# A change to a kernel

A Trainium2 kernel in raw Bass. Each change is traced through the code before it is run; then its result is given, and at the end why.

## The inputs

From the reference program:

~~~python
kernel_name = 'mk_gps_d1_gnn_r32_1e6ff2'
~~~

The reference program's inputs, by name, type and shape:

~~~text
x: float32 [3125, 256]
src: int32 [53125]
dst: int32 [53125]
edge_attr_64: float32 [53125, 64]
L0_gnn_u: float32 [64, 128]
L0_gnn_W1: float32 [448, 512]
L0_gnn_b1: float32 [512]
L0_gnn_W2: float32 [512, 256]
L0_gnn_b2: float32 [256]
L0_mix_Wqkv: float32 [768, 256]
L0_mix_bqkv: float32 [768]
L0_mix_Wproj: float32 [256, 256]
L0_mix_bproj: float32 [256]
L0_mix_temperature: float32 [1, 8, 1, 1]
L0_ffn_router_w: float32 [8, 256]
L0_ffn_w1: float32 [8, 256, 256]
L0_ffn_b1: float32 [8, 256]
L0_ffn_w2: float32 [8, 256, 256]
L0_ffn_b2: float32 [8, 256]
~~~

## The kernel

This version passes the check below. Parts that the changes do not touch are left out, as marked.

~~~python
import concourse.bass as bass
from concourse import mybir
from contextlib import ExitStack
fp32 = mybir.dt.float32
bf16 = mybir.dt.bfloat16
i32 = mybir.dt.int32
u32 = mybir.dt.uint32
ALU = mybir.AluOpType
ACT = mybir.ActivationFunctionType
AX = mybir.AxisListType
def gps_layer(nc, x, src_col, src_row, edge_attr, u_in, W1, b1, W2, b2, WqkvT, bqkv, WprojT, bproj, temperature,
              routerT, ew1, eb1, ew2, eb2, out):
    N, C = x.shape
    P = 125
    T = N // P
    EA = edge_attr.shape[1]
    ET = src_col.shape[1]
# ... lines 18 to 20 left out
    NGR = ET // G4
# ... lines 22 to 28 left out
    KC = C // 128
    H = temperature.shape[0]
    D = C // H
    E = ew1.shape[0]
    OFF = 16
    QC = OFF * D // 128
    LF = 16 + D + 1
    VE = D + 1
# ... lines 37 to 48 left out
    SC = float(D) ** 0.25
    SC2, SC4 = SC * SC, SC ** 4
    assert T == 25 and NGR == 104 and G4 * (EA + 1) <= BANK - 250
    ctx = ExitStack()
    with ctx:
        def sb(name, shape, dt=fp32):
            return ctx.enter_context(nc.sbuf_tensor(name, shape, dt))
        def sem(name):
            return ctx.enter_context(nc.semaphore(name))
# ... lines 58 to 61 left out
        x_res = sb("x_res", [P, T, C])
        src_f = sb("src_f", [128, ET])
        src_off = sb("src_off", [128, ET])
        rank = sb("rank", [128, ET])
        addr = sb("addr", [128, ET], u32)
        src_i = addr[:, :].bitcast(i32)
        spare_row = sb("spare_row", [128, 1])
        srow = sb("srow", [128, 2, CH * 128], i32)
        edges = sb("edges", [128, 2, CH, F])
        same = sb("same", [128, SR, 128])
        sums = sb("sums", [128, OR, TW])
        below = sb("below", [128, 128])
        zeros = sb("zeros", [128, 128])
        ones = sb("ones", [128, 128])
        ident = sb("ident", [128, 128])
        upper = sb("upper", [P, P])
        wqkv = sb("wqkv", [128, KC, 3 * C])
        w1x = sb("w1x", [128, KC, HID])
        w1u = sb("w1u", [128, HID])
        w1a = sb("w1a", [EA + 1, HID])
        w2s = sb("w2s", [128, MC, C])
        wproj = sb("wproj", [128, KC, C])
        wr = sb("wr", [128, KC, E])
        NBR = 4 + 2 * E
# ... lines 86 to 91 stand in the diff
        mask = sb("mask", [2 * LF, 2 * VE])
        sq_half = sb("sq_half", [128, 1])
        bias3 = sb("bias3", [3, NBR, C], bf16)
        ones3 = sb("ones3", [3, P], bf16)
        ones3w = sb("ones3w", [3, 128], bf16)
        dst_row = sb("dst_row", [P, T])
        reg_start = sb("reg_start", [128, E])
        reg_part = sb("reg_part", [128, E])
        step_row = sb("step_row", [1, NS])
        pad_rows = sb("pad_rows", [128, XF])
        pad_idx = sb("pad_idx", [128, E], u32)
        row_idx = sb("row_idx", [P, 2, T], u32)
        exp_i = sb("exp_i", [1, NS], i32)
        row_i = sb("row_i", [1, NS], i32)
        r1 = sb("r1", [128, 16500])
        r1_off = [0]
        def carve(shape, dt=fp32, parts=None, at=None):
            n = 1
            for s in shape[1:]:
                n *= s
            words = (n + 1) // 2 if dt == bf16 else n
            o = r1_off[0] if at is None else at
            if at is None:
                r1_off[0] += words
            assert o + words <= 16500, o + words
            v = r1[0:shape[0], o:o + words]
            if dt != fp32:
                v = v.bitcast(dt)
                if dt == bf16:
                    v = v[:, 0:n]
            if len(shape) == 3:
                v = v.rearrange("p (a b) -> p a b", a=shape[1])
            elif len(shape) == 4:
                v = v.rearrange("p (a b c) -> p a b c", a=shape[1], b=shape[2])
            elif len(shape) == 5:
                v = v.rearrange("p (a b c d) -> p a b c d", a=shape[1], b=shape[2], c=shape[3])
            return v
        r1_off[0] = 0
        xT_all = carve([128, KC, T * P])
        hpre = carve([128, 2, MC * P])
        after_q = r1_off[0]
        xn = carve([P, 2, C])
        vn = carve([P, 2, H, VW])
        vr = carve([P, 2, H, VW])
        first_only = r1_off[0]
        r1_off[0] = after_q
        phT = carve([128, 4, QC * P])
        yT = carve([128, (H // 2) * P])
        sqs = carve([P, 2, C])
        attn = carve([P, 2, C])
        r1_off[0] = max(first_only, r1_off[0])
        xT = carve([128, 2, KC, P])
        kdup = carve([P, 2, H, 2 * D])
        last = carve([P, 2, H, LF])
        mq = carve([128, H // 2, QC, 2 * VW])
        ml = carve([2 * LF, H // 2, 2 * VW])
        attnT = carve([128, 2, KC, P])
        ssq = carve([P, 2, H])
        nm = carve([P, 2, H])
# ... lines 151 to 156 stand in the diff
        hpre2 = carve([128, 2, MC * P])
        after_xl = r1_off[0]
        aggT = carve([EA + 1, T * P])
        cinv = carve([P, T])
        cmax = carve([P, T])
        hs = carve([128, 2, MC * P])
        x2 = carve([P, 2, C])
        xl = carve([P, 2, C])
        tokr = carve([128, 2, KC * P])
        st2 = carve([P, 2, 6])
        mv2 = carve([P, 2, 2])
        sd2 = carve([P, 2, 1])
        rs2 = carve([P, 2, 1])
        lg = carve([P, T, E])
        pr = carve([P, T, E])
        pw = carve([P, T, E])
        eq = carve([P, T, E])
        pick = carve([P, T, E])
        slot = carve([P, T, E])
        most = max(t1 - t0 for t0, t1 in BATCHES)
        tot_b = carve([128, E * most])
        cumt_b = carve([128, E * most])
        keeps = {n_: carve([128, E, n_]) for n_ in sorted({t1 - t0 for t0, t1 in BATCHES})}
# ... lines 180 to 183 left out
        both = carve([P, T, E])
# ... lines 185 to 210 left out
        phi = r2t[0:P, 0:2 * H * OFF * D].rearrange("p (u h o d) -> p u h o d", u=2, h=H, o=OFF)
        ew1_s = r2t[:, 0:NW].rearrange("p (k n) -> p k n", k=KC)
        ew2_s = r2t[:, NW:2 * NW].rearrange("p (k n) -> p k n", k=KC)
        ps = ctx.enter_context(nc.psum_tensor("ps", [128, 8 * BANK], fp32))
        def bank(b, parts=128, a=0, z=BANK):
            return ps[0:parts, b * BANK + a:b * BANK + z]
# ... lines 217 to 229 left out
        sums_ready = sem("sums_ready")
# ... lines 231 to 252 left out
        kv_ps = sem("kv_ps")
        kdup_ready = sem("kdup_ready")
        vn_ready = sem("vn_ready")
        ksq_ready = sem("ksq_ready")
        phi_ready = sem("phi_ready")
        ssq_ready = sem("ssq_ready")
        nm_ready = sem("nm_ready")
        rk2_ready = sem("rk2_ready")
        rk_ready = sem("rk_ready")
        vr_ready = sem("vr_ready")
        kn_ready = sem("kn_ready")
        last_ready = sem("last_ready")
        m_added = sem("m_added")
        m_copied = sem("m_copied")
        mT_ps = sem("mT_ps")
        mT_taken = sem("mT_taken")
        m_ready = sem("m_ready")
        hpre_stored = [sem(f"hpre_stored{h}") for h in range(2)]
        xr_ready = sem("xr_ready")
        q_ps = sem("q_ps")
        qsq_ready = sem("qsq_ready")
        qssq_ready = sem("qssq_ready")
        qnm_ready = sem("qnm_ready")
# ... lines 276 to 281 stand in the diff
        qlast_ready = sem("qlast_ready")
        NJ = H + 2
        grp_ps = [sem(f"grp_ps{j}") for j in range(2)]
        grp_ready = [sem(f"grp_ready{j}") for j in range(2)]
        y_added = sem("y_added")
        yT_ready = sem("yT_ready")
        y_ps = sem("y_ps")
        ry_ready = sem("ry_ready")
        attn_ready = sem("attn_ready")
        attnT_ps = sem("attnT_ps")
        attnT_ready = sem("attnT_ready")
        proj_ps = sem("proj_ps")
        x1_ready = sem("x1_ready")
        ew_loaded = sem("ew_loaded")
        hpre_back = [sem(f"hpre_back{h}") for h in range(2)]
        ha_ps = sem("ha_ps")
        hsum_ready = sem("hsum_ready")
        hs_ready = sem("hs_ready")
        gnn_ps = sem("gnn_ps")
        x2_ready = sem("x2_ready")
        st2_ready = sem("st2_ready")
        mv2_ready = sem("mv2_ready")
        ve2_ready = sem("ve2_ready")
# ... lines 305 to 339 left out
        def wait(eng, s, n):
            if not (isinstance(n, int) and n <= 0):
                eng.wait_ge(s, n)
# ... lines 343 to 347 left out
                eng.sem_inc(gate)
        def tiles(body, behind, between=()):
            between = dict(between)
            for t in range(T + behind):
                if t in between:
                    between[t]()
                body(t, t % 2, t // 2)
        def table_sb(k):
            w = (srow[:, 0, :].bitcast(fp32), srow[:, 1, :].bitcast(fp32), same[:, :, :].rearrange("p r c -> p (r c)"),
                 edges[:, :, :, :].rearrange("p h c f -> p (h c f)"))[k]
            return w[0:P, 0:T * TW].rearrange("p (t f) -> p t f", t=T)
        def edge_sum(j):
            return j // CH, j // CH % 2, j % CH
        def before1(t):
            return PRE + (3 * min(t, T) + 1) // 2
        def before2(t):
            return before1(T) + min(NGR - before1(T), -(-(NGR - before1(T)) * min(t, T) // (T - 1)))
        def pass1_groups(t):
            return list(range(before1(t), before1(t + 1))) if t < T else []
        def pass2_groups(t):
            return list(range(before2(t), before2(t + 1))) if t < T else []
        def dedup_at(g):
            if g < PRE:
# ... lines 371 to 377 stand in the diff
                return at_[0:P, 0:2 * FT * C].rearrange("p (a t c) -> p a t c", a=2, t=FT)
            w = 2 * FT * C
            return r2t[0:P, (g - 2) * w:(g - 1) * w].rearrange("p (a t c) -> p a t c", a=2, t=FT)
        def step_at(st, d):
            s, h, nth = st
            return s + d, (h + d) % SB, nth + (h + d) // SB
        def steps(eng, body, lo, ahead):
            n = (NS - ahead - lo) // SB
            body([(s, s % SB, s // SB) for s in range(lo)])
            with eng.Fori(0, n) as i:
                body([(i * SB + (lo + k), (lo + k) % SB, i + (lo + k) // SB) for k in range(SB)])
            body([(s, s % SB, s // SB) for s in range(lo + n * SB, NS + 2)])
        def some(st):
            return not isinstance(st[0], int) or 0 <= st[0] < NS
        def inside(t):
            return not isinstance(t, int) or 0 <= t < T
        def overlapped(v, u, h0, nh, off):
            w = v[:, u, h0:h0 + nh, off:]
            return bass.AP(w.tensor, w.offset, [w.ap[0], [2 * D, nh], [1, OFF - off], [1, D]])
        def split(t, j):
            return t * (NJ // 2) + (j // 2 + 1)
        @block.sync
        def _(sp):
            def load_rows(c):
                wait(sp, same_ready, CH * (c - 1))
                sp.dma_start(srow[:, c % 2, :], src_row[c * CH:(c + 1) * CH, :].rearrange("c p -> (c p)")
                             .rearrange("(a n) -> a n", a=1).to_broadcast([128, CH * 128])).then_inc(srow_loaded[c % 2], 16)
# ... lines 405 to 422 left out
            sp.wait_ge(dedup_ps, NGR)
            for k in range(G4):
                sp.wait_ge(added[k], 16 * NGR)
# ... lines 426 to 428 left out
            def load_hpre(t, u, k):
                if not inside(t):
# ... lines 431 to 473 left out
        def _(pool):
# ... lines 475 to 504 left out
            pool.affine_select(out=sq_half[:, :], in_=sq_half[:, :], compare_op=ALU.is_ge, fill=0.5, base=-D,
# ... lines 506 to 523 left out
            pool.memset(vn[:, :, :, D:VE], 1.0 / N).then_inc(mix_init, 1)
            pool.memset(last[:, :, :, LF - 1:LF], 1.0).then_inc(mix_init, 1)
            pool.sem_inc(mix_init)
            pool.wait_ge(tables_zeroed, 16 * G4)
            for g in range(NGR):
                if g % (CH // G4) == 0:
                    pool.wait_ge(addr_ready, g // (CH // G4) + 1)
                pool.wait_ge(sums_ready, g + 1)
# ... lines 532 to 564 left out
        def _(act):
# ... lines 566 to 577 left out
            load(temp[:, :], temperature.rearrange("(a n) -> a n", a=1).to_broadcast([P, H]))
# ... lines 579 to 583 left out
            def sums_copy(g):
                b, c0 = dedup_at(g)
                act.wait_ge(dedup_ps, g + 1)
                wait(act, added[G4 - 1], 16 * (g - OR // G4 + 2))
                r0 = g % (OR // G4) * G4
                act.activation(sums[:, r0:r0 + G4, 0:F], bank(b, 128, c0, c0 + G4 * F).rearrange("p (k f) -> p k f", k=G4),
                               ACT.Copy).then_inc(sums_ready, 1)
            act.wait_ge(tables_zeroed, 16 * G4)
            for g in range(PRE):
                sums_copy(g)
            act.wait_ge(x_loaded, 32)
            for t in range(T):
                act.activation(x_dev[:, t, :], x_res[:, t, :], ACT.Copy, accum_out=x_sum[:, t:t + 1]).then_inc(x_stats, 1)
            act.wait_ge(x_stats, T)
            act.activation(neg_mean[:, :], x_sum[:, :], ACT.Copy, scale=-1.0 / C).then_inc(x_stats, 1)
            act.wait_ge(x_stats, T + 1)
            for t in range(T):
                act.activation(x_dev[:, t, :], x_res[:, t, :], ACT.Square, bias=neg_mean[:, t:t + 1],
                               accum_out=rstd[:, t:t + 1]).then_inc(x_stats, 1)
            act.wait_ge(x_stats, 2 * T + 1)
            act.activation(rstd[:, :], rstd[:, :], ACT.Copy, scale=1.0 / C, bias=LN_EPS).then_inc(var_ready, 1)
# ... lines 605 to 609 left out
            def xT_copy(t, u):
                if not inside(t):
# ... lines 612 to 614 left out
                act.activation(xT[:, u, :, :], bank(0, 128, 0, KC * P).rearrange("p (k c) -> p k c", k=KC),
                               ACT.Copy).then_inc(xT_ready, 1)
            def pass1(t, u, k):
                if inside(t):
                    gs = pass1_groups(t)
                    sums_copy(gs[0])
                    wait(act, kv_ps, t + 1)
                    wait(act, phi_ready, t - 1)
                    act.activation(kdup[:, u, :, :].rearrange("p h (a d) -> p h a d", a=2),
                                   bank(1 + u, P, 0, C).rearrange("p (h d) -> p h d", h=H).unsqueeze(2)
                                   .to_broadcast([P, H, 2, D]), ACT.Copy).then_inc(kdup_ready, 1)
                    wait(act, m_added, t - 1)
                    act.activation(vn[:, u, :, 0:D], bank(1 + u, P, C, 2 * C).rearrange("p (h d) -> p h d", h=H),
                                   ACT.Copy, scale=1.0 / N).then_inc(vn_ready, 1)
                    act.activation(phi[:, u, :, 0, :], bank(1 + u, P, 0, C).rearrange("p (h d) -> p h d", h=H),
                                   ACT.Square).then_inc(ksq_ready, 1)
                    hold(act, xT_ready, t + 1)
                    act.activation(xT_all[:, :, bass.ds(t * P, P)], xT[:, u, :, :], ACT.Copy).then_inc(xT_kept, 1)
                    xT_copy(t + 1, 1 - u)
                    for g in gs[1:]:
                        sums_copy(g)
                    wait(act, rk2_ready, t + 1)
                    act.activation(rr[:, u, :], r2[:, u, :], ACT.Sqrt).then_inc(rk_ready, 1)
            xT_copy(0, 0)
            act.wait_ge(mix_init, 4)
            tiles(pass1, 0)
            act.wait_ge(m_added, T)
            def q_square(t, u):
                if not inside(t):
# ... lines 644 to 661 stand in the diff
                wait(act, attnT_ps, t + 1)
                act.activation(attnT[:, u, :, :], bank(7, 128, 0, KC * P).rearrange("p (k c) -> p k c", k=KC),
                               ACT.Copy).then_inc(attnT_ready, 1)
            def pass2(t, u, k):
                if inside(t):
                    for j in range(NJ):
                        rows = 2 * LF if j == H else 128
                        if j < NJ - 1:
                            wait(act, grp_ps[j % 2], split(t, j))
                            wait(act, y_added, t * (H // 2 + 1) + max(j // 2 - 1, 0))
                            act.activation(phT[0:rows, j // 2 % 2 * 2 + j % 2, :], bank(1 + j % 2, rows, 0, QC * P),
                                           ACT.Copy).then_inc(grp_ready[j % 2], 1)
                        else:
                            wait(act, grp_ps[j % 2], split(t, j))
                            wait(act, hpre_stored[u], k * 16)
                            act.activation(hpre[:, u, :], bank(1 + j % 2, 128, 0, MC * P), ACT.Copy).then_inc(grp_ready[j % 2], 1)
                            hold(act, grp_ready[j % 2], split(t, j))
                            act.dma_start(hpre_dram[bass.ds(t * 128, 128), :], hpre[:, u, :]).then_inc(hpre_stored[u], 16)
                        if j in (3, 5, 7) and len(pass2_groups(t)) > (j - 3) // 2:
                            sums_copy(pass2_groups(t)[(j - 3) // 2])
                        if j == 2:
                            q_square(t + 2, u)
                        if j == 4:
# ... lines 685 to 698 stand in the diff
                act.wait_ge(aggT_ps, b + 1)
                act.activation(aggT[0:EA, b * BPB * P:b * BPB * P + nb], bank((0, 7, 5, 6)[b % 4], EA, 0, nb),
                               ACT.Copy).then_inc(aggT_ready, 1)
            def relu(t, u):
                if not inside(t):
                    return
                wait(act, hsum_ready, t + 1)
                act.activation(hs[:, u, :], hs[:, u, :], ACT.Relu).then_inc(hs_ready, 1)
            def sd(t, u):
                if not inside(t):
                    return
                wait(act, ve2_ready, t + 1)
                act.activation(sd2[:, u, :], sd2[:, u, :], ACT.Sqrt).then_inc(sd2_ready, 1)
            def tok_copy(t, u):
                if not inside(t):
                    return
                wait(act, tok_ps, t + 1)
                wait(act, lg_ps, t - 1)
                act.activation(tokr[:, u, :], bank(5, 128, 0, KC * P), ACT.Copy).then_inc(tokr_ready, 1)
                hold(act, xl_ready, t + 1)
                act.activation(xl_all[:, bass.ds(t, 1), 0:C].rearrange("p a c -> p (a c)"), xl[:, u, :],
                               ACT.Copy).then_inc(xl_kept, 1)
            def gnn(t, u, k):
# ... lines 722 to 730 left out
            def xsT_copy(st):
# ... lines 732 to 736 left out
                act.activation(xsT[:, h % 2, :], bank(h % 2, 128, 0, C), ACT.Copy).then_inc(xsT_ready, 1)
# ... lines 738 to 765 left out
        def _(pe):
            mm = pe.matmul
            def dedup(g):
# ... lines 769 to 772 left out
                wait(pe, sums_ready, g - 1 if g < PRE else g)
# ... lines 774 to 785 left out
            for b in (3, 4, 5, 6, 7):
                mm(bank(b), lhsT=zeros[:, 0:128], rhs=zeros[:, 0:1].to_broadcast([128, BANK]), start=True, stop=False, skip_group_check=True)
            def xT_of(t, u):
                if not inside(t):
# ... lines 790 to 792 left out
                wait(pe, sums_ready, before1(t - 1) + 1 if t else PRE)
# ... lines 794 to 796 left out
            def project(dst, xt, c0, width):
                for k in range(KC):
                    mm(dst, lhsT=xt[:, k, :], rhs=wqkv[:, k, c0:c0 + width], start=(k == 0), stop=False)
                return mm(dst, lhsT=ones3[:, :], rhs=bias3[:, c0 // C:(c0 + width) // C, :].rearrange("p a c -> p (a c)"), start=False, stop=True)
            def moments(t, u, g1):
                if not inside(t):
# ... lines 803 to 806 left out
                for h in range(H):
# ... lines 808 to 811 left out
                    mm(ps[a:a + VW, (4 + h // 2) * BANK:(5 + h // 2) * BANK], lhsT=vr[:, u, h, :],
                       rhs=phi[:, u, h, :, :].rearrange("p o d -> p (o d)"), start=False, stop=False, skip_group_check=True)
                wait(pe, last_ready, t + 1)
                for g in range(H // 2):
                    m = mm(bank(3, 2 * LF, g * 2 * VE, (g + 1) * 2 * VE),
                           lhsT=last[:, u, 2 * g:2 * g + 2, :].rearrange("p h f -> p (h f)"),
                           rhs=vn[:, u, 2 * g:2 * g + 2, 0:VE], start=False, stop=False, skip_group_check=True)
                m.then_inc(m_added, 1)
            def pass1(t, u, k):
                gs = pass1_groups(t)
                if inside(t):
                    wait(pe, xT_ready, t + 1)
                    dedup(gs[0])
                    wait(pe, kn_ready, t - 1)
                    wait(pe, vn_ready, t - 1)
                    project(bank(1 + u, P), xT[:, u], C, 2 * C).then_inc(kv_ps, 1)
                    xT_of(t + 1, 1 - u)
                if t == 0:
                    pe.wait_ge(xT_ready, 2)
                    for g in gs[1:]:
                        dedup(g)
                moments(t - 1, 1 - u, gs[1] if t and len(gs) > 1 else None)
            xT_of(0, 0)
            tiles(pass1, 1)
            def queries(t, u):
# ... lines 837 to 845 stand in the diff
                pe.wait_ge(m_copied, g + 1)
                if g >= 2:
                    pe.wait_ge(mT_taken, g - 1)
                for c in range(QC):
                    m = pe.transpose(bank(1 + g % 2, 128, c * 128, (c + 1) * 128), phi_m[:, g, c * 128:(c + 1) * 128], ident[:, :])
                m.then_inc(mT_ps, 1)
            pe.wait_ge(m_copied, H // 2)
            def group(t, u, j):
                if j == 0:
                    wait(pe, qphi_ready[0], t + 1)
                if j == H // 2:
                    wait(pe, qphi_ready[1], t + 1)
                if j == H:
                    wait(pe, qlast_ready, t + 1)
                wait(pe, grp_ready[j % 2], split(t, j) - 1)
                if j < H:
                    for c in range(QC):
                        m = pe.transpose(bank(1 + j % 2, 128, c * P, (c + 1) * P),
                                         phi[:, u, j, c * 4:(c + 1) * 4, :].rearrange("p o d -> p (o d)"), ident[0:P, 0:P])
                elif j == H:
                    for g in range(H // 2):
                        m = pe.transpose(bank(1 + j % 2, 2 * LF, g * P, (g + 1) * P),
                                         last[:, u, 2 * g:2 * g + 2, :].rearrange("p h f -> p (h f)"), ident[0:P, 0:P])
# ... lines 869 to 873 left out
                m.then_inc(grp_ps[j % 2], 1)
            def outputs(t, u, i):
                if t == 0 and i == 0:
                    pe.wait_ge(m_ready, 1)
                wait(pe, grp_ready[0], split(t, 2 * i))
                if i == 0:
                    wait(pe, yT_ready, t - 1)
                def y(h):
                    a = VW * (h % 2)
                    return ps[a:a + VW, (3 + u) * BANK + (h // 2) * P:(3 + u) * BANK + (h // 2 + 1) * P]
                if i < H // 2:
                    wait(pe, grp_ready[1], split(t, 2 * i + 1))
                    for c in range(QC):
                        for a in range(2):
                            m = mm(y(2 * i + a), lhsT=mq[:, i, c, a * VW:(a + 1) * VW], rhs=phT[:, i % 2 * 2 + a, c * P:(c + 1) * P],
                                   start=(i == 0 and c == 0), stop=False, skip_group_check=True)
                else:
                    for h in range(H):
                        m = mm(y(h), lhsT=ml[:, h // 2, (h % 2) * VW:(h % 2 + 1) * VW],
                               rhs=phT[0:2 * LF, 0, (h // 2) * P:(h // 2 + 1) * P], start=False, stop=(h >= H - 2),
                               skip_group_check=True)
                m.then_inc(y_added, 1)
            def y_T(t, u):
                if not inside(t):
                    return
                wait(pe, yT_ready, t + 1)
                wait(pe, attn_ready, t)
                for g in range(H // 2):
                    m = pe.transpose(bank(5, P, g * 2 * VW, (g + 1) * 2 * VW), yT[:, g * P:(g + 1) * P], ident[:, :])
                m.then_inc(y_ps, 1)
            def attn_T(t, u):
                if not inside(t):
                    return
                wait(pe, attn_ready, t + 1)
                wait(pe, x1_ready, t)
                for k in range(KC):
                    m = pe.transpose(bank(7, 128, k * P, (k + 1) * P), attn[:, u, k * 128:(k + 1) * 128], ident[0:P, 0:P])
                m.then_inc(attnT_ps, 1)
            def proj(t, u):
                if not inside(t):
                    return
                wait(pe, attnT_ready, t + 1)
                dst = bank(7, P, 256, 256 + C)
                for k in range(KC):
                    mm(dst, lhsT=attnT[:, u, k, :], rhs=wproj[:, k, :], start=(k == 0), stop=False)
                mm(dst, lhsT=ones3[:, :], rhs=bias3[:, 3, :], start=False, stop=True).then_inc(proj_ps, 1)
            def pass2(t, u, k):
# ... lines 921 to 927 stand in the diff
                    queries(t + 2, u)
                    group(t, u, 2)
                    group(t, u, 3)
                    outputs(t, u, 0)
                    sums_of(0)
                    y_T(t - 1, 1 - u)
                    group(t, u, 4)
                    group(t, u, 5)
                    outputs(t, u, 1)
                    sums_of(1)
                    attn_T(t - 1, 1 - u)
                    group(t, u, 6)
                    group(t, u, 7)
                    outputs(t, u, 2)
                    sums_of(2)
                    proj(t - 1, 1 - u)
                    group(t, u, 8)
                    outputs(t, u, 3)
                    group(t, u, 9)
                    outputs(t, u, 4)
                else:
                    y_T(t - 1, 1 - u)
                    attn_T(t - 1, 1 - u)
                    proj(t - 1, 1 - u)
            queries(1, 1)
            tiles(pass2, 2)
            pe.wait_ge(x1_ready, T)
            pe.wait_ge(mean_ready, 1)
            for b in range(NBK):
                wait(pe, aggT_ready, b - 3)
                for t in range(b * BPB, min((b + 1) * BPB, T)):
                    m = pe.transpose(bank((0, 7, 5, 6)[b % 4], EA, t % BPB * P, (t % BPB + 1) * P), table_sb(0)[:, t, 0:EA], ident[0:P, 0:P])
                m.then_inc(aggT_ps, 1)
            pe.wait_ge(aggT_ready, NBK)
            pe.wait_ge(agg_one, 1)
            def ha(t, u):
                if not inside(t):
                    return
                wait(pe, hsum_ready, t - 1)
                for m in range(MC):
                    z = mm(bank(1 + u, 128, m * P, (m + 1) * P), lhsT=w1a[:, m * 128:(m + 1) * 128], rhs=aggT[:, bass.ds(t * P, P)],
                           start=True, stop=True)
                z.then_inc(ha_ps, 1)
            def layer2(t, u):
                if not inside(t):
# ... lines 973 to 979 left out
            def tok_T(t, u):
                if not inside(t):
# ... lines 982 to 987 left out
            def router(t, u):
                if not inside(t):
# ... lines 990 to 1063 left out
        def _(v):
            n = [0]
            def link(ins):
                n[0] += 1
                ins.then_inc(dve_step, 1)
                v.wait_ge(dve_step, n[0])
# ... lines 1070 to 1074 left out
            v.wait_ge(below_ready, 1)
            def compare(g):
                if g >= NGR:
                    return
                c, h, _ = edge_sum(g * G4)
                v.wait_ge(srow_loaded[h], 16 * (c // 2 + 1))
                wait(v, dedup_ps, g - SR // G4 + 1)
                for j in range(g * G4, (g + 1) * G4):
                    v.scalar_tensor_tensor(same[:, j % SR, :], srow[:, h, j % CH * 128:(j % CH + 1) * 128], src_f[:, j:j + 1],
                                           below[:, :], ALU.is_equal, ALU.mult, accum_out=rank[:, j:j + 1]).then_inc(same_ready, 1)
                if (g + 1) * G4 % CH == 0:
                    here = slice(c * CH, (c + 1) * CH)
                    v.wait_ge(same_ready, (c + 1) * CH)
                    link(v.scalar_tensor_tensor(rank[:, here], rank[:, here], 1.0, src_off[:, here], ALU.is_equal, ALU.mult))
                    v.tensor_scalar(addr[:, here], rank[:, here], spare_row[:, 0:1], None, ALU.add).then_inc(addr_ready, 1)
            for g in range(PRE + 2):
                compare(g)
            v.wait_ge(w_loaded, 16 * 15)
            link(v.tensor_tensor(bias_rows[:, :], bias_rows[:, :], bias_more[:, :], ALU.add))
            link(v.tensor_copy(bparts[:, 0, :], bias_rows[:, :]))
            link(v.tensor_tensor(brest[:, :], bias_rows[:, :], bparts[:, 0, :], ALU.subtract))
            link(v.tensor_copy(bparts[:, 1, :], brest[:, :]))
            link(v.tensor_tensor(brest[:, :], brest[:, :], bparts[:, 1, :], ALU.subtract))
            v.tensor_copy(bparts[:, 2, :], brest[:, :]).then_inc(bias_ready, 1)
# ... lines 1099 to 1104 stand in the diff
                if not inside(t):
                    return
                wait(v, xT_ps, t - 1)
                v.tensor_scalar(xn[:, u, :], x_res[:, bass.ds(t, 1), :].rearrange("p a c -> p (a c)"),
                                neg_mean[:, bass.ds(t, 1)], rstd[:, bass.ds(t, 1)], ALU.add, ALU.mult).then_inc(xn_ready, 1)
            def heads(ap, w):
                return ap.rearrange("p (h d) -> p h d", h=H) if w is None else ap.unsqueeze(2).to_broadcast([P, H, w])
            def keys(t, u):
                if not inside(t):
                    return
                kb = heads(bank(1 + u, P, 0, C), None)
                wait(v, ksq_ready, t + 1)
                v.tensor_reduce(ssq[:, u, :], phi[:, u, :, 0, :], AX.X, ALU.add).then_inc(ssq_ready, 1)
                wait(v, ssq_ready, t + 1)
                v.tensor_scalar(nm[:, u, :], ssq[:, u, :], EPS2, 1.0 / SC2, ALU.max, ALU.mult).then_inc(nm_ready, 1)
                wait(v, nm_ready, t + 1)
                v.reciprocal(r2[:, u, :], nm[:, u, :]).then_inc(rk2_ready, 1)
                wait(v, rk2_ready, t + 1)
                wait(v, vn_ready, t + 1)
                wait(v, m_added, t - 1)
                v.tensor_tensor(vr[:, u, :, 0:VE], vn[:, u, :, 0:VE], heads(r2[:, u, :], VE), ALU.mult).then_inc(vr_ready, 1)
                wait(v, kdup_ready, t + 1)
                v.tensor_tensor(phi[:, u, :, 1:, :], kb.unsqueeze(2).to_broadcast([P, H, OFF - 1, D]),
                                overlapped(kdup, u, 0, H, 1), ALU.mult).then_inc(phi_ready, 1)
                wait(v, rk_ready, t + 1)
                v.tensor_tensor(last[:, u, :, 16:16 + D], kb, heads(rr[:, u, :], D), ALU.mult).then_inc(kn_ready, 1)
                wait(v, kn_ready, t + 1)
                v.tensor_tensor(last[:, u, :, 0:16], last[:, u, :, 16:32], last[:, u, :, 32:48], ALU.mult).then_inc(last_ready, 1)
            def pass1(t, u, k):
                xn_of(t + 1, 1 - u)
                keys(t - 1, 1 - u)
                for g in pass1_groups(t):
                    compare(g + 2)
            xn_of(0, 0)
            v.wait_ge(mix_init, 4)
            tiles(pass1, 1)
            def xr(t, u):
                if not inside(t):
                    return
                hold(v, q_ps, t - 1)
                v.tensor_copy(xT[:, u, :, :], xT_all[:, :, bass.ds(t * P, P)]).then_inc(xr_ready, 1)
            def norm_a(t, u):
                if not inside(t):
                    return
                wait(v, qsq_ready, t + 1)
                v.tensor_reduce(ssq[:, u, :], heads(sqs[:, u, :], None), AX.X, ALU.add).then_inc(qssq_ready, 1)
                wait(v, qssq_ready, t + 1)
                v.tensor_scalar(nm[:, u, :], ssq[:, u, :], SC2, EPS2, ALU.mult, ALU.max).then_inc(qnm_ready, 1)
                wait(v, qnm_ready, t + 1)
                v.reciprocal(r2[:, u, :], nm[:, u, :]).then_inc(qinv_ready, 1)
# ... lines 1155 to 1175 stand in the diff
                    return
                wait(v, qlin_ready, t + 1)
                v.tensor_tensor(last[:, u, :, 0:16], last[:, u, :, 16:32], last[:, u, :, 32:48], ALU.mult).then_inc(qlast_ready, 1)
            def x1(t, u):
                if not inside(t):
                    return
                wait(v, proj_ps, t + 1)
                xv = x_res[:, bass.ds(t, 1), :].rearrange("p a c -> p (a c)")
                v.tensor_tensor(xv, bank(7, P, 256, 256 + C), xv, ALU.add).then_inc(x1_ready, 1)
            def yT_copy(t, u):
                if not inside(t):
                    return
                wait(v, y_added, (t + 1) * (H // 2 + 1))
                wait(v, y_ps, t)
                v.tensor_copy(yT[:, :], bank(3 + u, 128, 0, (H // 2) * P)).then_inc(yT_ready, 1)
            def normalise(t, u):
                if not inside(t):
                    return
                wait(v, y_ps, t + 1)
                yv = bank(5, P).rearrange("p (h e) -> p h e", h=H)
                v.reciprocal(ry[:, u, :], yv[:, :, D:VE].rearrange("p h e -> p (h e)")).then_inc(ry_ready, 1)
                wait(v, ry_ready, t + 1)
                wait(v, attnT_ps, t - 1)
                v.tensor_tensor(heads(attn[:, u, :], None), yv[:, :, 0:D], heads(ry[:, u, :], D), ALU.mult).then_inc(attn_ready, 1)
            def pass2(t, u, k):
# ... lines 1201 to 1209 left out
                for g in pass2_groups(t):
# ... lines 1211 to 1219 left out
            for g in range(H // 2):
                v.wait_ge(mT_ps, g + 1)
                v.tensor_scalar(mq[:, g, 0, :], bank(1 + g % 2, 128, 0, 128), sq_half[:, 0:1], None, ALU.mult)
# ... lines 1223 to 1226 left out
            v.tensor_tensor(ml.rearrange("p g (a e) -> p g a e", a=2)[:, :, :, 0:VE],
                            bank(3, 2 * LF, 0, H * VE).rearrange("p (g a e) -> p g a e", g=H // 2, a=2),
                            mask[:, :].rearrange("p (a e) -> p a e", a=2).unsqueeze(1).to_broadcast([2 * LF, H // 2, 2, VE]),
                            ALU.mult).then_inc(m_ready, 1)
# ... lines 1231 to 1243 left out
            v.tensor_tensor(acc[:, :, 0:EA], acc[:, :, 0:EA], cinv.unsqueeze(2).to_broadcast([P, T, EA]), ALU.mult).then_inc(mean_ready, 1)
            def hsum(t, u, k):
                if not inside(t):
# ... lines 1247 to 1251 left out
            def x2_of(t, u):
                if not inside(t):
# ... lines 1254 to 1264 left out
            def xl_of(t, u):
                if not inside(t):
# ... lines 1267 to 1272 left out
                v.tensor_scalar(xl[:, u, :], x2[:, u, :], mv2[:, u, 0:1], rs2[:, u, :], ALU.subtract, ALU.mult).then_inc(xl_ready, 1)
# ... lines 1274 to 1276 left out
            def lg_of(t, u):
                if not inside(t):
# ... lines 1279 to 1286 left out
            def wide(a):
                return a.unsqueeze(2).to_broadcast([P, a.shape[1], E])
# ... lines 1289 to 1293 left out
            def soften(b):
# ... lines 1295 to 1303 left out
                link(v.tensor_tensor(p_, p_, wide(r_), ALU.mult))
            def pick_one(b, m):
# ... lines 1306 to 1313 left out
                link(v.scalar_tensor_tensor(k_, rank8[:, :].unsqueeze(1).to_broadcast([P, n_, E]), float(E), eq,
                                            ALU.add, ALU.mult))
                link(v.tensor_reduce(r_, k_, AX.X, ALU.max))
                link(v.tensor_tensor(eq, k_, wide(r_), ALU.is_equal))
                if m == 0:
                    link(v.scalar_tensor_tensor(w_, eq, -2.0, p_, ALU.mult, ALU.add))
                else:
                    v.tensor_tensor(both[:, t0:t1, :], first[:, t0:t1, :], eq, ALU.add).then_inc(mask_ready, 1)
            def weights(b):
# ... lines 1323 to 1327 left out
                link(v.tensor_tensor(meta[:, :, t0:t1, 0], top[:, :, t0:t1], r_.unsqueeze(1).to_broadcast([P, 2, t1 - t0]),
                                     ALU.mult))
            def place(b):
# ... lines 1331 to 1338 left out
                link(v.tensor_tensor_scan(cumt_b[:, 0:E * n_], keep.rearrange("p e t -> p (e t)"), tot_b[:, 0:E * n_],
                                          0.0, ALU.mult, ALU.add))
# ... lines 1341 to 1343 left out
                link(v.tensor_tensor(sl, sl, carry[0:P, :].unsqueeze(1).to_broadcast([P, n_, E]), ALU.add))
# ... lines 1345 to 1348 left out
                for m in range(2):
                    link(v.tensor_tensor(pick[:, 0:n_, :], sl, (first, second)[m][:, t0:t1, :], ALU.mult))
# ... lines 1351 to 1369 left out
            link(v.tensor_tensor_scan(e_end, ones[0:1, 0:E], e_pad, 0.0, ALU.mult, ALU.add))
            link(v.tensor_tensor(past, step_row[:, :].unsqueeze(2).to_broadcast([1, NS, E]),
                                 e_end.unsqueeze(1).to_broadcast([1, NS, E]), ALU.is_ge))
            link(v.tensor_reduce(exp_f, past, AX.X, ALU.add))
            link(v.tensor_tensor(pasts, past, e_pad.unsqueeze(1).to_broadcast([1, NS, E]), ALU.mult))
            link(v.tensor_reduce(row_f, pasts, AX.X, ALU.add))
            link(v.tensor_tensor(row_f, step_row[:, :], row_f, ALU.subtract))
            link(v.scalar_tensor_tensor(row_f, exp_f, float(REG), row_f, ALU.mult, ALU.add))
            link(v.tensor_scalar(row_f, row_f, float(E * REG), None, ALU.min))
            link(v.tensor_copy(row_i[:, :], row_f))
            link(v.tensor_scalar(exp_f, exp_f, float(E - 1), float(C), ALU.min, ALU.mult))
# ... lines 1381 to 1395 left out
            def weigh(st):
# ... lines 1397 to 1401 left out
                v.tensor_scalar(ys[:, h, :], bank(6 + h % 2, 128, 0, C), xs[:, h, C:C + 1], None, ALU.mult).then_inc(ys_ready, 1)
# ... lines 1403 to 1442 left out
~~~

## The check

Each version is built for the chip and then run in the instruction-level simulator with its race detector on. The run must end, and the outputs must be finite and agree with the reference within bounds. A version can fail by a data race, a semaphore race, a deadlock, NaN or inf, wrong values, a read of memory that it has not written, or a refusal by the build. The simulator fills memory that was never written with NaN and refuses most reads of bytes that still belong to an earlier tile.

## Change 1, to the kernel above

~~~diff
--- before.py
+++ after.py
@@ -86,6 +86,7 @@
         bias_rows = sb("bias_rows", [NBR, C])
         u0 = sb("u0", [128, 1])
         temp = sb("temp", [P, H])
+        temp2 = sb("temp2", [P, H])
         x_sum = sb("x_sum", [P, T])
         neg_mean = sb("neg_mean", [P, T])
         rstd = sb("rstd", [P, T])
@@ -151,6 +152,7 @@
         r2 = carve([P, 2, H])
         rr = carve([P, 2, H])
         rq = carve([P, 2, H])
+        rq2 = carve([P, 2, H])
         ry = carve([P, 2, H])
         r1_off[0] = 0
         xl_all = carve([P, T, XF])
@@ -276,6 +278,7 @@
         qinv_ready = sem("qinv_ready")
         qroot_ready = sem("qroot_ready")
         rq_ready = sem("rq_ready")
+        rq2_ready = sem("rq2_ready")
         qdup_ready = sem("qdup_ready")
         qlin_ready = sem("qlin_ready")
         qphi_ready = [sem(f"qphi_ready{h}") for h in range(2)]
@@ -371,7 +374,9 @@
                 return g % 2, 250
             if g < before1(T):
                 return 0, 250
-            return (6, 0)[next(t for t in range(T) if g < before2(t + 1)) % 2], 0
+            return 6, 0
+        def q_home(u):
+            return bank(0, P, u * C, (u + 1) * C)
         def outputs_of(g):
             if g < 2:
                 at_ = (srow[:, :, :].rearrange("p h c -> p (h c)").bitcast(fp32), sums[:, :, :].rearrange("p r f -> p (r f)"))[g]
@@ -644,18 +649,12 @@
                     return
                 wait(act, q_ps, t + 1)
                 wait(act, qssq_ready, t - 1)
-                act.activation(sqs[:, u, :], bank((0, 6)[u], P, 0, C), ACT.Square).then_inc(qsq_ready, 1)
+                act.activation(sqs[:, u, :], q_home(u), ACT.Square).then_inc(qsq_ready, 1)
             def q_root(t, u):
                 if not inside(t):
                     return
                 wait(act, qinv_ready, t + 1)
                 act.activation(rr[:, u, :], r2[:, u, :], ACT.Sqrt).then_inc(qroot_ready, 1)
-            def q_rows(t, u):
-                if not inside(t):
-                    return
-                wait(act, qdup_ready, t + 1)
-                wait(act, grp_ps[0], (t - 2) * (NJ // 2) + (H // 2 + 1))
-                act.activation(last[:, u, :, 16:16 + D], kdup[:, u, :, 0:D], ACT.Copy).then_inc(qlin_ready, 1)
             def attn_copy(t, u):
                 if not inside(t):
                     return
@@ -685,14 +684,11 @@
                             q_root(t + 2, u)
                         if j == 5:
                             attn_copy(t - 1, 1 - u)
-                        if j == 7:
-                            q_rows(t + 2, u)
                 else:
                     attn_copy(t - 1, 1 - u)
             for t in range(2):
                 q_square(t, t)
                 q_root(t, t)
-                q_rows(t, t)
             tiles(pass2, 2)
             for b in range(NBK):
                 nb = min(BPB, T - b * BPB) * P
@@ -837,9 +833,11 @@
                 if not inside(t):
                     return
                 wait(pe, xr_ready, t + 1)
-                wait(pe, qdup_ready, t - 1)
-                wait(pe, sums_ready, before2(max(t - 2, 0)))
-                project(bank((0, 6)[u], P, 0, C), xT[:, u], 0, C).then_inc(q_ps, 1)
+                if t < 2:
+                    wait(pe, sums_ready, before1(T))
+                wait(pe, qphi_ready[1], t - 1)
+                wait(pe, qlin_ready, t - 1)
+                project(q_home(u), xT[:, u], 0, C).then_inc(q_ps, 1)
             pe.wait_ge(xT_ready, T)
             queries(0, 0)
             for g in range(H // 2):
@@ -921,7 +919,6 @@
                 if inside(t):
                     def sums_of(k):
                         if len(pass2_groups(t)) > k:
-                            wait(pe, qdup_ready, min(t + 2, T))
                             dedup(pass2_groups(t)[k])
                     group(t, u, 0)
                     group(t, u, 1)
@@ -1099,6 +1096,7 @@
             v.wait_ge(brow_ps, 1)
             v.tensor_tensor(w1a[EA:EA + 1, :], ps[EA:EA + 1, 3 * BANK:3 * BANK + HID], w1a[EA:EA + 1, :], ALU.add).then_inc(brow_read, 1)
             link(v.tensor_scalar(temp[:, :], temp[:, :], SC2, None, ALU.mult))
+            link(v.tensor_tensor(temp2[:, :], temp[:, :], temp[:, :], ALU.mult))
             v.wait_ge(std_ready, 1)
             link(v.reciprocal(rstd[:, :], rstd[:, :]))
             def xn_of(t, u):
@@ -1155,21 +1153,26 @@
             def norm_b(t, u):
                 if not inside(t):
                     return
+                qv = heads(q_home(u), None)
+                wait(v, qinv_ready, t + 1)
+                v.tensor_tensor(rq2[:, u, :], r2[:, u, :], temp2[:, :], ALU.mult).then_inc(rq2_ready, 1)
+                wait(v, rq2_ready, t + 1)
+                v.tensor_tensor(kdup[:, u, :, :].rearrange("p h (a d) -> p h a d", a=2),
+                                qv.unsqueeze(2).to_broadcast([P, H, 2, D]),
+                                rq2[:, u, :].unsqueeze(2).unsqueeze(2).to_broadcast([P, H, 2, D]), ALU.mult).then_inc(qdup_ready, 1)
                 wait(v, qroot_ready, t + 1)
                 v.tensor_tensor(rq[:, u, :], rr[:, u, :], temp[:, :], ALU.mult).then_inc(rq_ready, 1)
                 wait(v, rq_ready, t + 1)
-                v.tensor_tensor(kdup[:, u, :, :].rearrange("p h (a d) -> p h a d", a=2),
-                                heads(bank((0, 6)[u], P, 0, C), None).unsqueeze(2).to_broadcast([P, H, 2, D]),
-                                rq[:, u, :].unsqueeze(2).unsqueeze(2).to_broadcast([P, H, 2, D]), ALU.mult).then_inc(qdup_ready, 1)
+                wait(v, grp_ps[0], (t - 2) * (NJ // 2) + (H // 2 + 1))
+                v.tensor_tensor(last[:, u, :, 16:16 + D], qv, heads(rq[:, u, :], D), ALU.mult).then_inc(qlin_ready, 1)
             def products(t, u, g):
                 if not inside(t):
                     return
-                qb = kdup[:, u, :, 0:D]
                 if g == 0:
                     wait(v, qdup_ready, t + 1)
                     wait(v, grp_ps[0], (t - 2) * (NJ // 2) + (H // 2 + 1))
                 hh = slice(g * H // 2, (g + 1) * H // 2)
-                v.tensor_tensor(phi[:, u, hh], qb[:, hh].unsqueeze(2).to_broadcast([P, H // 2, OFF, D]),
+                v.tensor_tensor(phi[:, u, hh], heads(q_home(u), None)[:, hh].unsqueeze(2).to_broadcast([P, H // 2, OFF, D]),
                                 overlapped(kdup, u, g * H // 2, H // 2, 0), ALU.mult).then_inc(qphi_ready[g], 1)
             def pairs(t, u):
                 if not inside(t):
~~~

### Trace

1. The diff, hunk by hunk.
 - `temp2`: new SBUF tile [P, H].
 - `rq2`: new carve [P, 2, H] in `r1`.
 - `rq2_ready`: new semaphore.
 - `dedup_at`: pass-2 groups always use bank 6. `q_home(u)` is bank 0, columns u*C to (u+1)*C.
 - ACT: `q_square` reads `q_home(u)`. `q_rows` and its three calls go, with its waits on `qdup_ready` and `grp_ps[0]`.
 - PE `queries`: writes `q_home(u)` and has new waits on `sums_ready`, `qphi_ready[1]`, `qlin_ready`.
 - PE `sums_of`: loses its `qdup_ready` wait.
 - DVE: `temp2` is formed; `norm_b` forms `rq2`, `kdup`, `rq`, then `last`; `products` reads PSUM in place of `kdup` as its first input.

2. Shapes. `bank(7, P, 256, 256 + C)` beside 512-column banks bounds C at 256. The plain `heads` layout with `QC * P` columns, OFF = 16 and T = 25 fits C = 256, KC = 2, H = 8, D = 32, QC = 4, NJ = 10. `q_home(0)` is then columns 0 to 255 and `q_home(1)` columns 256 to 511: both inside one 2 KiB bank.

3. Space in `r1`. Taking VW = 64 and MC = 4, the widest that the 512-column uses allow: 6250 + 1000 = 7250. The first arm reaches 7250 + 512 + 1024 + 1024 = 9810; the second reaches 7250 + 2000 + 500 + 512 + 512 = 10774. Then xT 500, kdup 1024, last 784, mq 2048, ml 512, attnT 500 give 16142. `ssq`, `nm`, `r2`, `rr`, `rq`, `rq2`, `ry` add 112 words: 16254. The assert at 16500 holds. `temp2` grows SBUF by 32 bytes a partition.

4. New names. Is `temp2` written before `norm_b`? `link(v.tensor_tensor(temp2...` increments `dve_step` and waits, long before pass 2. `rq2` is written from `r2` after `qinv_ready`, then waited on by `rq2_ready` t + 1. Both are DVE only, so written before read.

5. Values. `kdup` holds q * r2 * temp², and `products` multiplies by the bare q: q_i q_j temp² r2. Formerly each factor carried rq = sqrt(r2) * temp, whose square is the same. `last` keeps one factor rq. The algebra agrees.

6. Operands. `products` has one PSUM input (`q_home`) and one SBUF input (`kdup`). The `kdup` and `last` instructions also have one PSUM tensor each. The Trainium skill, on PSUM, allows a VectorE instruction at most one tensor input there. These are within that rule.

7. Bank 6. Is a pass-2 group put on live moments or on an uncopied group? PE passes `pe.wait_ge(m_copied, H // 2)` before `tiles(pass2, 2)`, and `dedup` waits `sums_ready` g, so each bank-6 group waits for the previous copy. Bank 6 no longer holds queries, so the lost `qdup_ready` wait protected nothing that remains.

8. Bank 0 handover from pass 1. `pe.wait_ge(xT_ready, T)` and, for t < 2, `wait(pe, sums_ready, before1(T))` drain the x transposes and the groups at column 250. Closed.

9. The moved `last` write. PE reads `last` at group j = 8, whose count is split(t, 8) = 5t + 5. For tile t + 2 the wait is t*5 + 5, the same count. Tiles 0 and 1 skip it, as the counts are -5 and 0. Could this new wait in `norm_b(t + 2)` block DVE work that PE needs before group(t, 8)? Among other counts, PE needs `yT_ready` t and `attn_ready` t there. `norm_b` already waits `qroot_ready`, which ACT raises at j = 4, after y_T is issued; whether `normalise(t - 1)` stands before it is in the DVE body, left out at 1201 to 1209. No cycle is shown.

10. Same-half reuse. `queries(2)` waits `qphi_ready[1]` and `qlin_ready` at 1: tile 0's second half of products and its linear row. `kdup`'s read precedes those products, and `qphi_ready[0]`'s instruction precedes them on the in-order VectorE queue. `queries(12)` waits 11, and `queries(24)` waits 23: always tile t - 2. Bytes of one half are protected.

11. The other half. What keeps PE's write of tile t away from reads of tile t - 1? In the old code these were banks 0 and 6. Now both are bank 0, partitions 0 to 124. The Trainium skill's PSUM page says that accesses of two engines to the same bank and quadrant collide even at disjoint columns, reads by ScalarE and VectorE against each other included. The kernel itself guards this in pass 1: `wait(pe, sums_ready, before1(t - 1) + 1 if t else PRE)` precedes an x transpose whose columns 0 to 249 are disjoint from the group's columns at 250.

12. Start of pass 2. PE issues `queries(0, 0)`, the four transposes of M, then `queries(1, 1)`. Its added counts are `qphi_ready[1]` 0 and `qlin_ready` 0, which are skipped. `q_ps` 1 frees ACT to run `q_square(0)` on columns 0 to 255. `queries(1, 1)` has no `qsq_ready` wait; the remaining ones are `xr_ready` 2 and `sums_ready`. `xr(1)` holds on `q_ps` 0, so its own count does not require tile 0's reads. Nothing printed orders PE's write of columns 256 to 511 after `q_square(0)`, or after DVE's reads in `norm_b(0)` and `products(0)`.

13. ACT against DVE at the same place. ACT runs `q_square(0)`, `q_root(0)` after `qinv_ready` 1, then `q_square(1)` after `q_ps` 2. DVE's `norm_b(0)` needs the same `qinv_ready` 1 and then reads bank 0 for `kdup`. Both are freed by one event and read the same bank. Only a DVE order with `norm_a(1)` before `norm_b(0)` would separate them; that order is left out.

14. A middle trip, t = 10. PE `queries(12)` waits for products and `qlin` of tile 10. Tile 11's `products` may run once group(9, 8) is finished (count 50), which is before PE enters trip 10. So DVE may still be reading columns 256 to 511 while PE writes 0 to 255. A close could come only from `xr_ready` 13, if `xr(12)` stands after tile 11's products on the VectorE queue; the lines that place it are left out. For the start, step 12 would need `xr(1)` placed behind all of tile 0's reads.

15. Weighing. Space, operands, values and the single-half reuse close. Deadlock through the moved `grp_ps[0]` wait is possible but not shown. The strongest fault is the shared bank 0: the new waits count tile t - 2 and leave tile t - 1's reads of the same bank without a printed order, most openly between tiles 0 and 1. The forecast is a bank conflict reported as a data race, with doubt because the DVE issue order could close it.

Verdict before the run: it fails with a data race (chance of passing: 37 in 100).

### Result

The version failed with a data race.

~~~text
PsumBankConflict: PSUM bank conflict (core 0): DVE READ(ps) and the earlier PE WRITE(ps) both use PSUM bank 0, partitions 0-31, and nothing orders them: the earlier instruction is PE instruction #644 and engine DVE is only synchronized with PE instructions through #642.
Prior Instruction I-5793 :  PE Matmult out=[dt.float32@ps_set+256:[[4096, 125], [1, 256]]] in=[dt.float32@wqkv_set+768:[[1536, 128], [1, 256]], dt.float32@r1_set+11149:[[16500, 128], [1, 125]]] start_tensor_calc=False stop_tensor_calc=False tile_size=(128, 128) tile_position=(0, 0) 
Current Instruction I-11685 : DVE TensorTensor wait:S[rq2_ready]>=1 out=[dt.float32@r1_set+11274:[[16500, 125], [1, 512]]] in=[dt.float32@ps_set:[[4096, 125], [32, 8], [0, 2], [1, 32]], dt.float32@r1_set+16222:[[16500, 125], [1, 8], [0, 2], [0, 32]]] op=AluOpType.mult  update:S[qdup_ready]++1
~~~

## Trying a fix

Step 12 found it: PE #644 writes q_home(1), from column 256, while the DVE kdup read after rq2_ready 1 uses q_home(0); DVE is synchronized through #642. One consumer, norm_b, must finish bank 0 before the next projection waits on qdup_ready; later reads need SBUF.

~~~diff
--- before.py
+++ after.py
@@ -87,5 +87,4 @@
         u0 = sb("u0", [128, 1])
         temp = sb("temp", [P, H])
-        temp2 = sb("temp2", [P, H])
         x_sum = sb("x_sum", [P, T])
         neg_mean = sb("neg_mean", [P, T])
@@ -153,5 +152,4 @@
         rr = carve([P, 2, H])
         rq = carve([P, 2, H])
-        rq2 = carve([P, 2, H])
         ry = carve([P, 2, H])
         r1_off[0] = 0
@@ -279,5 +277,4 @@
         qroot_ready = sem("qroot_ready")
         rq_ready = sem("rq_ready")
-        rq2_ready = sem("rq2_ready")
         qdup_ready = sem("qdup_ready")
         qlin_ready = sem("qlin_ready")
@@ -836,6 +833,5 @@
                 if t < 2:
                     wait(pe, sums_ready, before1(T))
-                wait(pe, qphi_ready[1], t - 1)
-                wait(pe, qlin_ready, t - 1)
+                wait(pe, qdup_ready, t)
                 project(q_home(u), xT[:, u], 0, C).then_inc(q_ps, 1)
             pe.wait_ge(xT_ready, T)
@@ -1097,5 +1093,4 @@
             v.tensor_tensor(w1a[EA:EA + 1, :], ps[EA:EA + 1, 3 * BANK:3 * BANK + HID], w1a[EA:EA + 1, :], ALU.add).then_inc(brow_read, 1)
             link(v.tensor_scalar(temp[:, :], temp[:, :], SC2, None, ALU.mult))
-            link(v.tensor_tensor(temp2[:, :], temp[:, :], temp[:, :], ALU.mult))
             v.wait_ge(std_ready, 1)
             link(v.reciprocal(rstd[:, :], rstd[:, :]))
@@ -1155,15 +1150,10 @@
                     return
                 qv = heads(q_home(u), None)
-                wait(v, qinv_ready, t + 1)
-                v.tensor_tensor(rq2[:, u, :], r2[:, u, :], temp2[:, :], ALU.mult).then_inc(rq2_ready, 1)
-                wait(v, rq2_ready, t + 1)
-                v.tensor_tensor(kdup[:, u, :, :].rearrange("p h (a d) -> p h a d", a=2),
-                                qv.unsqueeze(2).to_broadcast([P, H, 2, D]),
-                                rq2[:, u, :].unsqueeze(2).unsqueeze(2).to_broadcast([P, H, 2, D]), ALU.mult).then_inc(qdup_ready, 1)
                 wait(v, qroot_ready, t + 1)
                 v.tensor_tensor(rq[:, u, :], rr[:, u, :], temp[:, :], ALU.mult).then_inc(rq_ready, 1)
                 wait(v, rq_ready, t + 1)
-                wait(v, grp_ps[0], (t - 2) * (NJ // 2) + (H // 2 + 1))
-                v.tensor_tensor(last[:, u, :, 16:16 + D], qv, heads(rq[:, u, :], D), ALU.mult).then_inc(qlin_ready, 1)
+                v.tensor_tensor(kdup[:, u, :, :].rearrange("p h (a d) -> p h a d", a=2),
+                                qv.unsqueeze(2).to_broadcast([P, H, 2, D]),
+                                rq[:, u, :].unsqueeze(2).unsqueeze(2).to_broadcast([P, H, 2, D]), ALU.mult).then_inc(qdup_ready, 1)
             def products(t, u, g):
                 if not inside(t):
@@ -1173,9 +1163,12 @@
                     wait(v, grp_ps[0], (t - 2) * (NJ // 2) + (H // 2 + 1))
                 hh = slice(g * H // 2, (g + 1) * H // 2)
-                v.tensor_tensor(phi[:, u, hh], heads(q_home(u), None)[:, hh].unsqueeze(2).to_broadcast([P, H // 2, OFF, D]),
+                v.tensor_tensor(phi[:, u, hh], kdup[:, u, hh, 0:D].unsqueeze(2).to_broadcast([P, H // 2, OFF, D]),
                                 overlapped(kdup, u, g * H // 2, H // 2, 0), ALU.mult).then_inc(qphi_ready[g], 1)
             def pairs(t, u):
                 if not inside(t):
                     return
+                wait(v, qdup_ready, t + 1)
+                wait(v, grp_ps[0], (t - 2) * (NJ // 2) + (H // 2 + 1))
+                v.tensor_copy(last[:, u, :, 16:16 + D], kdup[:, u, :, 0:D]).then_inc(qlin_ready, 1)
                 wait(v, qlin_ready, t + 1)
                 v.tensor_tensor(last[:, u, :, 0:16], last[:, u, :, 16:32], last[:, u, :, 32:48], ALU.mult).then_inc(qlast_ready, 1)
~~~

Bank 0 now passes from projection to q_square, through qsq_ready to DVE, then through qdup_ready to the next projection. Both products factors carry rq, so values agree. The linear copy waits for grp_ps[0] in pairs, where qlin_ready already implied that wait. Space shrinks. The remaining risks are the left-out VectorE order: norm_b(t) must precede norm_a(t + 1), and pairs(t) must precede the kdup rewrite in norm_b(t + 2). Both are likely. Chance of passing: 80 in 100.

The patched version passed the check.

The pass confirms the order through `qdup_ready`; the patched version was not run on a chip. It cures the fault and closes step 13's pair. It gives up `temp2`, `rq2`, the direct PSUM reads that formed `phi` and `last`, and the overlap of tile 1's projection with tile 0's `norm_b`. It keeps both query halves in bank 0, the groups of pass 2 in bank 6, and the linear row on VectorE in place of `q_rows`. "later reads need SBUF" is too strong: a wait for them could do. The forecast guessed the VectorE order, and the pass bears out `norm_b(t)` before `norm_a(t + 1)`.

## Why change 1 failed

The bank and quadrant decide, not the columns: the Trainium skill's PSUM page says that two engines on one bank and quadrant collide even at disjoint columns, so a chip would be harmed if the accesses overlap. Before the change, `bank((0, 6)[u], P, 0, C)` kept neighbouring tiles in separate banks, and waits that count tile t - 2 were enough. Not run on a chip.

The trace in hindsight. The forecast was right, and step 12 decided it. Step 13 is false in "Only a DVE order with `norm_a(1)` before `norm_b(0)` would separate them": `xr(1)` placed behind tile 0's reads would also do it, through `xr_ready` 2 and `q_ps` 2. The message rules that placement out for the `kdup` read and settles the doubt of step 14 for the start; the middle trip of the failing version was not reached. The patched version would deadlock with `norm_a(1)` first, so its pass, together with the message, shows that step 13's pair was unordered too. Step 14 is false in "A close could come only from `xr_ready` 13": `norm_a(12)` placed before `norm_b(11)` on the VectorE queue would also do it, since it would order tile 11's reads after PE's write through `q_ps` 13. In the same way, `norm_a(1)` before `norm_b(0)` would order DVE's reads at the start, so not all of tile 0's reads had to precede `xr(1)`. Step 1 is wrong that `q_rows` had three calls: the diff removes two call lines, `q_rows(t + 2, u)` and `q_rows(t, t)`. The "four transposes of M" of step 12 are four groups of QC transposes each. Step 3 guessed VW and MC, but its 10774 and a `rq2` start of 16142 + 80 = 16222 match the message. Step 9's doubt stays open, since the patched version moves the `grp_ps[0]` wait from `norm_b` to `pairs`.

To carry over. When a change packs two double-buffered halves into one PSUM bank, check that accesses by two different engines to the two halves are ordered wherever they share a quadrant, since the bank and quadrant decide and waits that count tile t - 2 cover only the same half.
